# A change to a kernel

A Trainium2 kernel in Tile for eight cores. Each change is traced through the code before it is run; then its result is given, and at the end why.

## The inputs

From the reference program:

~~~python
kernel_name = 'mk_hybrid_d1_jaxref_r8_1bcb6a'
~~~

The reference program's inputs, by name, type and shape, before any split over the cores:

~~~text
L0_attn_a_hidden_states: bfloat16 [4, 512, 256]
L0_attn_a_Wq: bfloat16 [256, 256]
L0_attn_a_bq: bfloat16 [256]
L0_attn_a_Wk: bfloat16 [256, 256]
L0_attn_a_bk: bfloat16 [256]
L0_attn_a_Wv: bfloat16 [256, 256]
L0_attn_a_bv: bfloat16 [256]
L0_attn_a_Wo: bfloat16 [256, 256]
L0_attn_a_bo: bfloat16 [256]
L0_attn_a_latent_keys: bfloat16 [64, 256]
L0_attn_b_Wq: bfloat16 [256, 256]
L0_attn_b_Wk: bfloat16 [256, 256]
L0_attn_b_Wv: bfloat16 [256, 256]
L0_attn_b_Wo: bfloat16 [256, 256]
L0_attn_b_Wg1: bfloat16 [8, 256]
L0_attn_b_Wg2: bfloat16 [256, 8]
L0_attn_b_o_norm_weight: bfloat16 [8]
L0_ffn_Wsh_up: bfloat16 [2, 256, 128]
L0_ffn_Wsh_down: bfloat16 [2, 128, 256]
L0_ffn_Wrt_up: bfloat16 [16, 256, 128]
L0_ffn_Wrt_down: bfloat16 [16, 128, 256]
L0_ffn_W_router: bfloat16 [256, 16]
~~~

## The kernel

This version passes the check below. Lines that stand in the diff are not repeated here, as marked.

~~~python
import math
import numpy as np
import ml_dtypes
import concourse.bass as bass
from concourse import mybir
from concourse.replica_groups import get_cc_xor_peer_info
F32 = mybir.dt.float32
BF16 = mybir.dt.bfloat16
F16 = mybir.dt.float16
ALU = mybir.AluOpType
ACTF = mybir.ActivationFunctionType
AX = mybir.AxisListType
BIG = 1e30
MASK16 = 60000.0
N_EXP = 16
PTW = 768
OFF_A, OFF_B = 64, 576
Q_LO = (0, 64, 128, 192)
def input_shard_spec():
    return {"L0_attn_a_hidden_states": (("core_a", "core_b"), None, None)}
def _parity_tables():
    inv = 1.0 / 10000.0 ** (np.arange(0, 8, 2, dtype=np.float32) / np.float32(8))
    out = np.zeros((2, 128, 128), np.float32)
    r = np.arange(128)
    for p in range(2):
        for t in range(2):
            chunk = 2 * (4 * t + r // 32) + p
            pos = (chunk * 32 + r % 32).astype(np.float32)
            f = pos[:, None] * inv[None, :].astype(np.float32)
            c, s = np.cos(f), np.sin(f)
            sc = np.float32(1.0 / math.sqrt(8))
            out[p, :, 32 + t * 8:32 + t * 8 + 8] = np.concatenate([c, c], 1) * sc
            out[p, :, 48 + t * 8:48 + t * 8 + 8] = np.concatenate([-s, s], 1) * sc
            for n in range(16):
                b, w = n // 4, n % 4
                kc = 2 * (2 * b + w % 2) + (p if w < 2 else 1 - p)
                out[p, :, t * 16 + n] = np.where(kc == chunk, BIG, np.where(kc > chunk, -BIG, 0.0))
        for b in range(4):
            w = r // 32
            kc = 2 * (2 * b + w % 2) + np.where(w < 2, p, 1 - p)
            pos = (kc * 32 + r % 32).astype(np.float32)
            f = pos[:, None] * inv[None, :].astype(np.float32)
            c, s = np.cos(f), np.sin(f)
            out[p, :, 64 + b * 8:64 + b * 8 + 8] = np.concatenate([c, c], 1)
            out[p, :, 96 + b * 8:96 + b * 8 + 8] = np.concatenate([-s, s], 1)
    return out
def _const_tables():
    r = np.arange(128)
    ident = np.eye(128, dtype=np.float32)
    tri = np.where(np.arange(64)[None, :] >= (r % 64)[:, None], 3.0e38, 0.0)
    ind = (r[:, None] // 32 == np.arange(4)[None, :]) / 32.0
    m8 = (r[:, None] // 16 == np.arange(8)[None, :]) * 1.0
    m16 = (r[:, None] // 8 == np.arange(16)[None, :]) * 1.0
    kc = np.zeros((128, 4, 24), np.float32)
    for b in range(4):
        kc[r, b, 4 * b + r // 32] = -MASK16
        kc[:, b, 16] = 256.0
    e0 = np.zeros((128, 128), np.float32)
    e0[0] = 1.0
    rsc = np.where((r % 32 >= 8) & (r % 32 < 24), MASK16, 1.0).astype(np.float32)[:, None]
    t16 = np.concatenate([ident, ind, kc.reshape(128, 96), e0], 1).astype(np.float16)
    tb = np.concatenate([ident, tri, m8, m16], 1).astype(ml_dtypes.bfloat16)
    return t16, tb, rsc
def kernel(tc, ins, outs):
    from contextlib import ExitStack
    nc = tc.nc
    with ExitStack() as es:
        _body(tc, nc, ins, outs[0], es)
def _body(tc, nc, ins, out, es):
    V, S, G, T = nc.vector, nc.scalar, nc.gpsimd, nc.tensor
    W = {k.replace("L0_", ""): v for k, v in ins.items()}
    cpool = es.enter_context(tc.sbuf_pool(name="const", bufs=1))
    wpool = es.enter_context(tc.sbuf_pool(name="work", bufs=2))
    spool = es.enter_context(tc.sbuf_pool(name="small", bufs=4))
    mpool = es.enter_context(tc.sbuf_pool(name="mid", bufs=4))
    psum = es.enter_context(tc.psum_pool(name="psum", bufs=6))
    pacc = es.enter_context(tc.psum_pool(name="pacc", bufs=1))
    def ct(shape, dt=BF16, name=None):
# ... lines 79 to 88 stand in the diff
    for t in range(2):
        nc.sync.dma_start(
# ... lines 91 to 109 stand in the diff
    e0 = t16[:, 228:356]
    def load2(name, eng):
# ... lines 112 to 137 stand in the diff
    wo_b = load2("attn_b_Wo", nc.sync)
    wg1 = ct([8, 256], name="wg1")
# ... lines 140 to 168 stand in the diff
    latT = ct([128, 2, 64], name="latT")
    V.tensor_copy(out=latT[:], in_=pt[:])
    latbd = ct([128, 2, 8, 64], name="latbd")
    for j in range(2):
        V.tensor_tensor(
            out=latbd[:, j],
            in0=latT[:, j].unsqueeze(1).to_broadcast([128, 8, 64]),
# ... lines 176 to 204 stand in the diff
            T.matmul(
                pb[:, u],
                lhsT=latbd[:, j, (kt % 4) * 2:(kt % 4) * 2 + 2, :],
                rhs=woTa[:, j],
                start=True, stop=True,
# ... lines 210 to 368 stand in the diff
        inc0 = bin(peer.peer_dma_mask).count("1")
        cc.remote_dma(
            xpar[:].rearrange("p k t -> p (k t)"), xown[:].rearrange("p k t -> p (k t)"),
# ... lines 372 to 378 stand in the diff
    def rope(pq, dst, cmp, ctl, stl):
        a = wpool.tile([128, 32, 8], F32, name="ra")
        b = wpool.tile([128, 32, 8], F32, name="rb")
        V.tensor_tensor(out=a[:], in0=pq, in1=ctl.unsqueeze(1).to_broadcast([128, 32, 8]), op=ALU.mult)
        V.tensor_tensor(out=b[:, :, 0:4], in0=pq[:, :, 4:8], in1=stl[:, 0:4].unsqueeze(1).to_broadcast([128, 32, 4]), op=ALU.mult)
# ... lines 384 to 403 stand in the diff
            T.matmul(pkv[:], lhsT=xkv[:, k, b], rhs=wkv[:, k], start=(k == 0), stop=(k == 1))
        rope(
            pkv[:, 0:256].rearrange("p (h d) -> p h d", d=8), Kt[:, b, :, 0:8], kc[:, b].rearrange("p (h d) -> p h d", d=8),
            ptab[:, 64 + 8 * b:72 + 8 * b], ptab[:, 96 + 8 * b:104 + 8 * b],
        )
# ... lines 409 to 524 stand in the diff
~~~

## The check

Each version is built for the chip and then run in the instruction-level simulator with its race detector on. The run must end, and the outputs must be finite and agree with the reference within bounds. A version can fail by a data race, a semaphore race, a deadlock, NaN or inf, wrong values, a read of memory that it has not written, or a refusal by the build. The simulator fills memory that was never written with NaN and refuses most reads of bytes that still belong to an earlier tile. Tile gives a tile its slot at its first write; tiles of one tag take their slots in the order in which the code first writes them, while other ready work may be reordered; a deadlock over slots is found when the kernel is built.

## Change 1, to the kernel above

~~~diff
--- before.py
+++ after.py
@@ -79,10 +79,14 @@
         return cpool.tile(shape, dt, name=name)
     def ps(shape, dt=F32, name="ps"):
         return psum.tile(shape, dt, tag="ps", name=name)
+    prep_n = [0]
+    def ps2(shape, dt=F32, name="psp"):
+        prep_n[0] ^= 1
+        return pacc.tile(shape, dt, tag=f"acc{prep_n[0]}", name=name)
     xown = ct([128, 2, 256], F16, name="xown")
     xpar = ct([128, 2, 256], F16, name="xpar")
     xkv = ct([128, 2, 4, 2, 64], F16, name="xkv")
-    gath = ct([128, 8, 2, 256], name="gath")
+    gath = ct([128, 2, 8, 256], name="gath")
     par = nc.sync.snap(nc.sync.partition_id() % 2)
     xin = ct([128, 2, 256], name="xin")
     xsrc = W["attn_a_hidden_states"][0].rearrange("(t i q s) d -> q t i s d", t=2, i=4, q=2, s=32)
@@ -91,19 +95,16 @@
             out=xin[:, t, :],
             in_=xsrc[bass.ds(par, 1), t].rearrange("q i s d -> (q i) s d"),
         )
-    ptab_d = nc.inline_tensor(_parity_tables(), name="parity_tables")
-    ptab = ct([128, 128], F32, name="ptab")
-    nc.sync.dma_start(out=ptab[:], in_=ptab_d[bass.ds(par, 1)].rearrange("q p f -> (q p) f"))
     t16_np, tb_np, rsc_np = _const_tables()
     tb_d = nc.inline_tensor(tb_np, name="const_bf16")
     t16_d = nc.inline_tensor(t16_np, name="const_f16")
     rsc_d = nc.inline_tensor(rsc_np, name="const_f32")
+    ptab_d = nc.inline_tensor(_parity_tables(), name="parity_tables")
     tb = ct([128, tb_np.shape[1]], name="tb")
-    nc.scalar.dma_start(out=tb[:], in_=tb_d[:])
     t16 = ct([128, t16_np.shape[1]], F16, name="t16")
-    nc.scalar.dma_start(out=t16[:], in_=t16_d[:])
     rsc = ct([128, 1], F32, name="rsc")
-    nc.scalar.dma_start(out=rsc[:], in_=rsc_d[:])
+    ptab = ct([128, 128], F32, name="ptab")
+    lat = ct([64, 256], name="lat")
     ident, tri, m8, m16 = tb[:, 0:128], tb[:, 128:192], tb[:, 192:200], tb[:, 200:216]
     ident16, ind = t16[:, 0:128], t16[:, 128:132]
     kconst = t16[:, 132:228].rearrange("p (b c) -> p b c", b=4)
@@ -112,26 +113,23 @@
         t = ct([128, 2, 256], name="w_" + name)
         eng.dma_start(out=t[:], in_=W[name].rearrange("(t p) f -> p t f", p=128))
         return t
-    lat = ct([64, 256], name="lat")
+    nc.scalar.dma_start(out=tb[:], in_=tb_d[:])
     nc.scalar.dma_start(out=lat[:], in_=W["attn_a_latent_keys"][:, :])
     wq_a = load2("attn_a_Wq", nc.scalar)
+    nc.scalar.dma_start(out=t16[:], in_=t16_d[:])
+    bqv = ct([128, 2, 2], name="bqv")
+    nc.scalar.dma_start(out=bqv[:, 0, :], in_=W["attn_a_bq"].rearrange("(t p) -> p t", p=128))
     wo_a = load2("attn_a_Wo", nc.scalar)
     wv_a = load2("attn_a_Wv", nc.scalar)
-    bqv = ct([128, 2, 2], name="bqv")
-    nc.scalar.dma_start(out=bqv[:, 0, :], in_=W["attn_a_bq"].rearrange("(t p) -> p t", p=128))
-    nc.scalar.dma_start(out=bqv[:, 1, :], in_=W["attn_a_bv"].rearrange("(t p) -> p t", p=128))
+    nc.sync.dma_start(out=bqv[:, 1, :], in_=W["attn_a_bv"].rearrange("(t p) -> p t", p=128))
     bo = ct([1, 256], name="bo")
-    nc.scalar.dma_start(out=bo[:], in_=W["attn_a_bo"].rearrange("(o f) -> o f", o=1))
+    nc.sync.dma_start(out=bo[:], in_=W["attn_a_bo"].rearrange("(o f) -> o f", o=1))
     wr = ct([128, 2, 16], name="wr")
     nc.sync.dma_start(out=wr[:], in_=W["ffn_W_router"].rearrange("(p k) e -> p k e", k=2))
     wup = ct([128, 18, 2, 128], name="wup")
     wdn = ct([128, 18, 256], name="wdn")
     nc.sync.dma_start(out=wup[:, 0:2], in_=W["ffn_Wsh_up"].rearrange("e (p k) d -> p e k d", k=2))
     nc.sync.dma_start(out=wdn[:, 0:2], in_=W["ffn_Wsh_down"].rearrange("e p h -> p e h"))
-    for q in range(2):
-        sl = slice(8 * q, 8 * q + 8)
-        nc.sync.dma_start(out=wup[:, 2 + 8 * q:10 + 8 * q], in_=W["ffn_Wrt_up"][sl].rearrange("e (p k) d -> p e k d", k=2))
-        nc.sync.dma_start(out=wdn[:, 2 + 8 * q:10 + 8 * q], in_=W["ffn_Wrt_down"][sl].rearrange("e p h -> p e h"))
     wq_b = load2("attn_b_Wq", nc.sync)
     wk_b = load2("attn_b_Wk", nc.sync)
     wv_b = load2("attn_b_Wv", nc.sync)
@@ -140,29 +138,50 @@
     nc.sync.dma_start(out=wg1[:], in_=W["attn_b_Wg1"][:, :])
     wg2 = ct([128, 2, 8], name="wg2")
     nc.sync.dma_start(out=wg2[:], in_=W["attn_b_Wg2"].rearrange("(t p) r -> p t r", p=128))
+    for q in range(2):
+        sl = slice(8 * q, 8 * q + 8)
+        nc.sync.dma_start(out=wup[:, 2 + 8 * q:10 + 8 * q], in_=W["ffn_Wrt_up"][sl].rearrange("e (p k) d -> p e k d", k=2))
+        nc.sync.dma_start(out=wdn[:, 2 + 8 * q:10 + 8 * q], in_=W["ffn_Wrt_down"][sl].rearrange("e p h -> p e h"))
+    nc.sync.dma_start(out=rsc[:], in_=rsc_d[:])
+    nc.sync.dma_start(out=ptab[:], in_=ptab_d[bass.ds(par, 1)].rearrange("q p f -> (q p) f"))
     onorm = ct([128, 8], name="onorm")
     nc.sync.dma_start(out=onorm[:], in_=W["attn_b_o_norm_weight"][:].partition_broadcast(128))
-    mhalf = ct([128, 32], F32, name="mhalf")
-    G.memset(mhalf[:], -0.5)
-    G.memset(gath[:], 0.0)
-    sel = ct([128, 16, 128], F16, name="sel")
-    G.tensor_copy(out=sel[:], in_=ident16[:, 0:16].unsqueeze(2).to_broadcast([128, 16, 128]))
+    V.memset(gath[:], 0.0)
+    cc = es.enter_context(tc.collective(replica_groups=[list(range(8))], shared_outs=[xpar[:], gath[:]], sems=3))
+    mhalf = ct([128, 1], F32, name="mhalf")
+    V.memset(mhalf[:], -0.5)
     rows = ct([128, 1280], F16, name="rows")
-    G.memset(rows[:], 0.0)
+    V.memset(rows[:], 0.0)
     gpad = ct([128, 2, 128], F16, name="gpad")
-    G.memset(gpad[:], 0.0)
+    V.memset(gpad[:], 0.0)
     Qt = ct([128, 2, 32, 32], F16, name="Qt")
-    G.memset(Qt[:], 0.0)
-    Kt = ct([128, 4, 32, 32], F16, name="Kt")
-    for b in range(4):
-        G.tensor_copy(out=Kt[:, b, :, 8:32], in_=kconst[:, b].unsqueeze(1).to_broadcast([128, 32, 24]))
+    V.memset(Qt[:], 0.0)
+    PT = ct([128, 32, PTW], name="PT")
+    V.memset(PT[:, :, 0:64], 0.0)
+    V.memset(PT[:, :, 512:576], 0.0)
     Vt = ct([128, 4, 32, 9], name="Vt")
-    G.memset(Vt[:, :, :, 8:9], 1.0)
-    PT = ct([128, 32, PTW], name="PT")
-    G.memset(PT[:, :, 0:64], 0.0)
-    G.memset(PT[:, :, 512:576], 0.0)
+    V.memset(Vt[:, :, :, 8:9], 1.0)
     def kslice(ap, k):
         return ap.rearrange("p (c k) -> p k c", k=2)[:, k]
+    def ln_tile(src, t, dsts):
+        st = spool.tile([128, 6], F32, name="st")
+        mv = spool.tile([128, 2], F32, name="mv")
+        V.bn_stats(out=st[:], in_=src[:, t])
+        V.bn_aggr(out=mv[:], in_=st[:])
+        rs = spool.tile([128, 1], F32, name="rs")
+        V.tensor_scalar(out=rs[:], in0=mv[:, 1:2], scalar1=1e-5, scalar2=None, op0=ALU.add)
+        G.tensor_tensor(out=rs[:], in0=rs[:], in1=mhalf[:], op=ALU.pow)
+        xn = wpool.tile([128, 256], F16, name="xn")
+        V.tensor_scalar(
+            out=xn[:], in0=src[:, t], scalar1=mv[:, 0:1], scalar2=rs[:], op0=ALU.subtract, op1=ALU.mult
+        )
+        px = ps([128, 2, 128], F16)
+        for k in range(2):
+            T.transpose(px[:, k], kslice(xn[:], k), ident16)
+        for eng, dst in dsts(px):
+            (S.copy if eng == "S" else V.tensor_copy)(out=dst[0], in_=dst[1])
+    def tcols(t):
+        return slice(t * 128, (t + 1) * 128)
     pt = ps([128, 2, 64], BF16)
     for j in range(2):
         T.transpose(pt[:, j], lat[:, j * 128:(j + 1) * 128], ident[0:64, 0:64])
@@ -176,29 +195,33 @@
             in1=m8.unsqueeze(2).to_broadcast([128, 8, 64]),
             op=ALU.mult,
         )
+    x1 = ct([128, 2, 256], F32, name="x1")
+    xnT = ct([128, 2, 256], F16, name="xnT1")
+    for t in range(2):
+        ln_tile(xin, t, lambda px: [("V", (xnT[:, :, tcols(t)], px[:]))])
     amat = ct([128, 2, 1024], F16, name="amat")
-    for k in range(2):
-        for j in range(2):
+    for j in range(2):
+        for k in range(2):
             pa = ps([128, 512])
             T.matmul(pa[:], lhsT=kslice(wq_a[:, j], k), rhs=latbd[:, j], start=True, stop=True)
             S.activation(amat[:, k, j * 512:(j + 1) * 512], pa[:], ACTF.Copy, scale=0.25)
     for j in range(2):
         pc = ps([1, 512])
         T.matmul(pc[:], lhsT=bqv[:, 0, j:j + 1], rhs=latbd[:, j], start=True, stop=True)
-        V.tensor_scalar(out=rows[0:1, j * 512:(j + 1) * 512], in0=pc[:], scalar1=0.25, scalar2=None, op0=ALU.mult)
-    def transpose_w(w, name, strided):
-        pw = ps([128, 2, 256], BF16)
+        S.activation(rows[0:1, j * 512:(j + 1) * 512], pc[:], ACTF.Copy, scale=0.25)
+    def transpose_w(w, strided):
+        pw = ps2([128, 2, 256], BF16)
         for a in range(2):
             for o in range(2):
                 src = kslice(w[:, o], a) if strided else w[:, o, a * 128:(a + 1) * 128]
                 T.transpose(pw[:, a, o * 128:(o + 1) * 128], src, ident)
         return pw
-    pw = transpose_w(wo_a, "woTa", False)
+    pw = transpose_w(wo_a, False)
     woTa = ct([128, 2, 256], name="woTa")
-    V.tensor_copy(out=woTa[:], in_=pw[:])
+    S.copy(out=woTa[:], in_=pw[:])
     bmat = ct([128, 8, 256], F16, name="bmat")
     for kk in range(4):
-        pb = ps([128, 2, 256])
+        pb = ps2([128, 2, 256])
         for u in range(2):
             kt = 2 * kk + u
             j = kt // 4
@@ -210,159 +233,152 @@
             )
         S.copy(out=bmat[:, 2 * kk:2 * kk + 2], in_=pb[:])
     cmat = ct([128, 2, 256], F16, name="cmat")
-    pcm = ps([128, 2, 256])
+    pcm = ps2([128, 2, 256])
     for k in range(2):
         for j in range(2):
             T.matmul(pcm[:, k], lhsT=kslice(wv_a[:, j], k), rhs=woTa[:, j], start=(j == 0), stop=(j == 1))
-    V.tensor_copy(out=cmat[:], in_=pcm[:])
-    pbr = ps([1, 256])
+    S.copy(out=cmat[:], in_=pcm[:])
+    pbr = ps2([1, 256])
     for j in range(2):
         T.matmul(pbr[:], lhsT=bqv[:, 1, j:j + 1], rhs=woTa[:, j], start=(j == 0), stop=(j == 1))
     V.tensor_tensor(out=rows[0:1, 1024:1280], in0=pbr[:], in1=bo[:], op=ALU.add)
-    def layernorm_T(src, dst):
-        st = spool.tile([128, 2, 6], F32, name="st")
-        mv = spool.tile([128, 2, 2], F32, name="mv")
-        for t in range(2):
-            V.bn_stats(out=st[:, t], in_=src[:, t])
-            V.bn_aggr(out=mv[:, t], in_=st[:, t])
-        ve = spool.tile([128, 2], F32, name="ve")
-        rs = spool.tile([128, 2], F32, name="rs")
-        V.tensor_scalar(out=ve[:], in0=mv[:, :, 1], scalar1=1e-5, scalar2=None, op0=ALU.add)
-        G.tensor_tensor(out=rs[:], in0=ve[:], in1=mhalf[:, 0:2], op=ALU.pow)
-        xn = wpool.tile([128, 2, 256], F16, name="xn")
-        for t in range(2):
-            V.tensor_scalar(
-                out=xn[:, t], in0=src[:, t], scalar1=mv[:, t, 0:1], scalar2=rs[:, t:t + 1],
-                op0=ALU.subtract, op1=ALU.mult,
-            )
-        px = ps([128, 2, 256], F16)
-        for t in range(2):
-            for k in range(2):
-                T.transpose(px[:, k, t * 128:(t + 1) * 128], kslice(xn[:, t], k), ident16)
-        V.tensor_copy(out=dst, in_=px[:])
-    x1 = ct([128, 2, 256], F32, name="x1")
-    xnT = ct([128, 2, 256], F16, name="xnT1")
-    layernorm_T(xin, xnT[:])
-    for t in range(2):
-        tsl = slice(t * 128, (t + 1) * 128)
-        w01 = wpool.tile([128, 16, 64], F16, name="w01")
-        ex = wpool.tile([128, 16, 64], F16, name="ex")
-        v8 = spool.tile([128, 16, 8], F32, name="v8")
-        d4 = spool.tile([128, 16, 4], F32, name="d4")
-        e4 = spool.tile([128, 16, 4], F32, name="e4")
-        s4 = spool.tile([128, 16], F32, name="s4")
-        nmx = spool.tile([128, 16], F32, name="nmx")
-        pls = []
-        for hh in range(2):
-            pl = ps([128, 8, 64])
-            pls.append(pl)
-            for k in range(2):
-                T.matmul(pl[:], lhsT=xnT[:, k, tsl], rhs=amat[:, k, hh * 512:(hh + 1) * 512], start=(k == 0), stop=False)
-            T.matmul(pl[:], lhsT=e0, rhs=rows[:, hh * 512:(hh + 1) * 512], start=False, stop=True)
-            for h in range(8):
-                V.max(out=v8[:, hh * 8 + h], in_=pl[:, h])
-            hsl = slice(hh * 8, hh * 8 + 8)
-            V.tensor_scalar(out=nmx[:, hsl], in0=v8[:, hsl, 0], scalar1=-1.0, scalar2=None, op0=ALU.mult)
-            for h in range(8):
-                S.activation(ex[:, hh * 8 + h], pl[:, h], ACTF.Exp, bias=nmx[:, hh * 8 + h:hh * 8 + h + 1])
-            V.tensor_tensor(
-                out=w01[:, hsl], in0=pl[:], in1=v8[:, hsl, 3:4].to_broadcast([128, 8, 64]), op=ALU.is_ge
-            )
-        V.tensor_tensor(
-            out=d4[:], in0=v8[:, :, 0:4], in1=nmx[:].unsqueeze(2).to_broadcast([128, 16, 4]), op=ALU.add
-        )
-        S.activation(e4[:], d4[:], ACTF.Exp)
-        V.tensor_reduce(out=s4[:], in_=e4[:], axis=AX.X, op=ALU.add)
-        V.reciprocal(out=s4[:], in_=s4[:])
-        G.tensor_tensor(out=ex[:], in0=ex[:], in1=s4[:].unsqueeze(2).to_broadcast([128, 16, 64]), op=ALU.mult)
-        V.tensor_tensor(out=ex[:], in0=ex[:], in1=w01[:], op=ALU.mult)
+    w01 = [ct([128, 16, 64], F16, name=f"w01_{t}") for t in range(2)]
+    exs = [ct([128, 16, 64], F16, name=f"ex_{t}") for t in range(2)]
+    v8 = ct([128, 2, 16, 8], F32, name="v8")
+    units = [(t, hh) for t in range(2) for hh in range(2)]
+    pls = {}
+    for t, hh in units:
+        pl = ps([128, 8, 64])
+        pls[t, hh] = pl
+        for k in range(2):
+            T.matmul(pl[:], lhsT=xnT[:, k, tcols(t)], rhs=amat[:, k, hh * 512:(hh + 1) * 512], start=(k == 0), stop=False)
+        T.matmul(pl[:], lhsT=e0, rhs=rows[:, hh * 512:(hh + 1) * 512], start=False, stop=True)
+    for t, hh in units:
+        pl = pls[t, hh]
+        hsl = slice(hh * 8, hh * 8 + 8)
+        for h in range(8):
+            V.max(out=v8[:, t, hh * 8 + h], in_=pl[:, h])
+        vv = v8[:, t, hsl]
+        d4 = spool.tile([128, 8, 4], F32, name="d4")
+        s4 = spool.tile([128, 8], F32, name="s4")
+        nb = spool.tile([128, 8], F32, name="nb")
+        V.tensor_tensor(out=d4[:], in0=vv[:, :, 0:4], in1=vv[:, :, 0:1].to_broadcast([128, 8, 4]), op=ALU.subtract)
+        S.activation(d4[:], d4[:], ACTF.Exp)
+        V.tensor_reduce(out=s4[:], in_=d4[:], axis=AX.X, op=ALU.add)
+        S.activation(s4[:], s4[:], ACTF.Ln)
+        V.scalar_tensor_tensor(out=nb[:], in0=s4[:], scalar=-1.0, in1=vv[:, :, 0], op0=ALU.mult, op1=ALU.subtract)
+        V.tensor_tensor(out=w01[t][:, hsl], in0=pl[:], in1=vv[:, :, 3:4].to_broadcast([128, 8, 64]), op=ALU.is_ge)
+        for h in range(8):
+            S.activation(exs[t][:, hh * 8 + h], pl[:, h], ACTF.Exp, bias=nb[:, h:h + 1])
+        V.tensor_tensor(out=exs[t][:, hsl], in0=exs[t][:, hsl], in1=w01[t][:, hsl], op=ALU.mult)
+    for t in range(2):
         wT = wpool.tile([128, 8, 128], F16, name="wT")
         for q in range(2):
             pq = ps([128, 4, 128], F16)
             for u in range(4):
-                T.transpose(pq[:, u], ex[:, (4 * q + u) * 2:(4 * q + u) * 2 + 2, :], ident16)
+                T.transpose(pq[:, u], exs[t][:, (4 * q + u) * 2:(4 * q + u) * 2 + 2, :], ident16)
             if q == 0:
                 S.copy(out=wT[:, 0:4], in_=pq[:])
             else:
                 V.tensor_copy(out=wT[:, 4:8], in_=pq[:])
         po = ps([128, 256])
         for k in range(2):
-            T.matmul(po[:], lhsT=xnT[:, k, tsl], rhs=cmat[:, k], start=(k == 0), stop=False)
+            T.matmul(po[:], lhsT=xnT[:, k, tcols(t)], rhs=cmat[:, k], start=(k == 0), stop=False)
         T.matmul(po[:], lhsT=e0, rhs=rows[:, 1024:1280], start=False, stop=False)
         for kt in range(8):
             T.matmul(po[:], lhsT=wT[:, kt], rhs=bmat[:, kt], start=False, stop=(kt == 7))
         V.tensor_tensor(out=x1[:, t], in0=po[:], in1=xin[:, t], op=ALU.add)
+    sel = ct([128, 16, 128], F16, name="sel")
+    G.tensor_copy(out=sel[:], in_=ident16[:, 0:16].unsqueeze(2).to_broadcast([128, 16, 128]))
     wqg = ct([128, 2, 512], name="wqg")
     wkv = ct([128, 2, 512], name="wkv")
-    for w, dst, nm in ((wq_b, wqg[:, :, 0:256], "q"), (wk_b, wkv[:, :, 0:256], "k"), (wv_b, wkv[:, :, 256:512], "v")):
-        pw = transpose_w(w, nm, True)
-        V.tensor_copy(out=dst, in_=pw[:])
-    pw = transpose_w(wo_b, "o", False)
+    for w, dst in ((wq_b, wqg[:, :, 0:256]), (wk_b, wkv[:, :, 0:256]), (wv_b, wkv[:, :, 256:512])):
+        pw = transpose_w(w, True)
+        S.copy(out=dst, in_=pw[:])
+    pw = transpose_w(wo_b, False)
     woTb = ct([128, 2, 256], name="woTb")
-    V.tensor_copy(out=woTb[:], in_=pw[:])
-    pg = ps([8, 256], BF16)
+    S.copy(out=woTb[:], in_=pw[:])
+    pg = ps2([8, 256], BF16)
     for o in range(2):
         T.transpose(pg[:, o * 128:(o + 1) * 128], wg2[:, o], ident)
     wg2T = ct([8, 256], name="wg2T")
-    V.tensor_copy(out=wg2T[:], in_=pg[:])
-    pg2 = ps([128, 2, 256])
+    S.copy(out=wg2T[:], in_=pg[:])
+    pg2 = ps2([128, 2, 256])
     for k in range(2):
         T.matmul(pg2[:, k], lhsT=kslice(wg1[:], k), rhs=wg2T[:], start=True, stop=True)
-    V.tensor_copy(out=wqg[:, :, 256:512], in_=pg2[:])
+    S.copy(out=wqg[:, :, 256:512], in_=pg2[:])
     def ffn(src, emit):
         xT = wpool.tile([128, 2, 256], F16, name="xT")
-        layernorm_T(src, xT[:])
-        pr = ps([128, 2, 16])
-        for t in range(2):
-            for k in range(2):
-                T.matmul(pr[:, t], lhsT=xT[:, k, t * 128:(t + 1) * 128], rhs=wr[:, k], start=(k == 0), stop=(k == 1))
+        pr = None
         r8 = spool.tile([128, 2, 8], F32, name="r8")
         rn = spool.tile([128, 2], F32, name="rn")
         rsum = spool.tile([128, 2], F32, name="rsum")
         re = spool.tile([128, 2, 16], F32, name="re")
+        pg = None
+        gT = wpool.tile([128, 256], F16, name="gT")
         for t in range(2):
-            V.max(out=r8[:, t], in_=pr[:, t])
-        V.tensor_scalar(out=rn[:], in0=r8[:, :, 0], scalar1=-1.0, scalar2=None, op0=ALU.mult)
-        for t in range(2):
-            S.activation(re[:, t], pr[:, t], ACTF.Exp, bias=rn[:, t:t + 1], accum_out=rsum[:, t:t + 1])
-        V.reciprocal(out=rsum[:], in_=rsum[:])
-        for t in range(2):
+            ln_tile(src, t, lambda px: [("V", (xT[:, :, tcols(t)], px[:]))])
+            pr = ps([128, 16])
+            for k in range(2):
+                T.matmul(pr[:], lhsT=xT[:, k, tcols(t)], rhs=wr[:, k], start=(k == 0), stop=(k == 1))
+            V.max(out=r8[:, t], in_=pr[:])
+            V.tensor_scalar(out=rn[:, t:t + 1], in0=r8[:, t, 0:1], scalar1=-1.0, scalar2=None, op0=ALU.mult)
+            S.activation(re[:, t], pr[:], ACTF.Exp, bias=rn[:, t:t + 1], accum_out=rsum[:, t:t + 1])
+            V.reciprocal(out=rsum[:, t:t + 1], in_=rsum[:, t:t + 1])
             V.scalar_tensor_tensor(
-                out=re[:, t], in0=pr[:, t], scalar=r8[:, t, 1:2], in1=re[:, t], op0=ALU.is_ge, op1=ALU.mult
+                out=re[:, t], in0=pr[:], scalar=r8[:, t, 1:2], in1=re[:, t], op0=ALU.is_ge, op1=ALU.mult
             )
             V.tensor_scalar(out=gpad[:, t, 0:16], in0=re[:, t], scalar1=rsum[:, t:t + 1], scalar2=None, op0=ALU.mult)
-        pg = ps([128, 256], F16)
-        for t in range(2):
-            T.transpose(pg[:, t * 128:(t + 1) * 128], gpad[:, t], ident16)
-        gT = wpool.tile([128, 256], F16, name="gT")
-        V.tensor_copy(out=gT[:], in_=pg[:])
+            pg = ps([128, 128], F16)
+            T.transpose(pg[:], gpad[:, t], ident16)
+            V.tensor_copy(out=gT[:, tcols(t)], in_=pg[:])
         acc = [pacc.tile([128, 256], F32, tag=f"acc{t}", name=f"acc{t}") for t in range(2)]
-        for pr_i in range(9):
+        mids = [None] * 9
+        pus = [None] * 9
+        def up(i):
             pu = ps([128, 2, 256])
             for u in range(2):
-                e = 2 * pr_i + u
                 for k in range(2):
-                    T.matmul(pu[:, u], lhsT=wup[:, e, k], rhs=xT[:, k], start=(k == 0), stop=(k == 1))
+                    T.matmul(pu[:, u], lhsT=wup[:, 2 * i + u, k], rhs=xT[:, k], start=(k == 0), stop=(k == 1))
             mid = mpool.tile([128, 2, 256], BF16, name="mid")
             S.activation(mid[:], pu[:], ACTF.Gelu)
-            if pr_i > 0:
-                pb = ps([128, 2, 256])
-                for u in range(2):
-                    T.matmul(pb[:, u], lhsT=sel[:, 2 * pr_i + u - 2], rhs=gT[:], start=True, stop=True)
-                mid2 = mpool.tile([128, 2, 256], BF16, name="mid2")
-                V.tensor_tensor(out=mid2[:], in0=mid[:], in1=pb[:], op=ALU.mult)
-                mid = mid2
-            for u in range(2):
-                e = 2 * pr_i + u
-                for t in range(2):
-                    T.matmul(acc[t][:], lhsT=mid[:, u, t * 128:(t + 1) * 128], rhs=wdn[:, e], start=(e == 0), stop=(e == 17))
-        for t in range(2):
-            emit(t, acc[t])
+            mids[i] = mid
+        def gate(i):
+            pb = ps([128, 2, 256])
+            for u in range(2):
+                T.matmul(pb[:, u], lhsT=sel[:, 2 * i + u - 2], rhs=gT[:], start=True, stop=True)
+            mid2 = cpool.tile([128, 2, 256], BF16, tag=f"mid2_{i}", name=f"mid2_{i}")
+            V.tensor_tensor(out=mid2[:], in0=mids[i][:], in1=pb[:], op=ALU.mult)
+            mids[i] = mid2
+        def down(i, t):
+            for u in range(2):
+                e = 2 * i + u
+                T.matmul(acc[t][:], lhsT=mids[i][:, u, tcols(t)], rhs=wdn[:, e], start=(e == 0), stop=(e == 17))
+        up(0)
+        up(1)
+        down(0, 0)
+        for i in range(2, 9):
+            up(i)
+            gate(i - 1)
+            if i > 2:
+                down(i - 2, 0)
+        gate(8)
+        down(7, 0)
+        down(8, 0)
+        emit(0, acc[0])
+        for i in range(9):
+            down(i, 1)
+        emit(1, acc[1])
     x2 = ct([128, 2, 256], F32, name="x2")
     ffn(x1, lambda t, a: V.tensor_tensor(out=x2[:, t], in0=a[:], in1=x1[:, t], op=ALU.add))
-    layernorm_T(x2, xown[:])
-    G.tensor_copy(out=xkv[:, :, :, 0], in_=xown[:].rearrange("p k (b s) -> p k b s", b=4))
-    cc = es.enter_context(tc.collective(replica_groups=[list(range(8))], shared_outs=[xpar[:], gath[:]], sems=3))
+    Kt = ct([128, 4, 32, 32], F16, name="Kt")
+    for b in range(4):
+        G.tensor_copy(out=Kt[:, b, :, 8:32], in_=kconst[:, b].unsqueeze(1).to_broadcast([128, 32, 24]))
+    for t in range(2):
+        ln_tile(x2, t, lambda px: [
+            ("V", (xown[:, :, tcols(t)], px[:])),
+            ("S", (xkv[:, :, 2 * t:2 * t + 2, 0], px[:].rearrange("p k (b s) -> p k b s", b=2))),
+        ])
     inc0 = 16
     for arm in tc.SwitchCoreId([mybir.EngineType.Pool], n=256):
         peer = get_cc_xor_peer_info(arm.logical, 1, node_id_4=arm.node_id_4)
@@ -372,7 +388,6 @@
             remote_sem=cc.sems[0], pid=peer.peer_pid, routing_id=peer.peer_routing_id, dma_engine_mask=peer.peer_dma_mask,
         )
     cc.wait_inc(cc.sems[0], inc0, acquire=[xpar[:]])
-    V.tensor_copy(out=xkv[:, :, :, 1], in_=xpar[:].rearrange("p k (b s) -> p k b s", b=4))
     qc = ct([128, 2, 256], F16, name="qc")
     kc = ct([128, 4, 256], F16, name="kc")
     sig = ct([128, 2, 256], F32, name="sig")
@@ -384,20 +399,24 @@
         V.tensor_tensor(out=b[:, :, 4:8], in0=pq[:, :, 0:4], in1=stl[:, 4:8].unsqueeze(1).to_broadcast([128, 32, 4]), op=ALU.mult)
         V.tensor_tensor(out=cmp, in0=a[:], in1=b[:], op=ALU.add)
         G.tensor_copy(out=dst, in_=cmp)
+    pqc = None
+    qTc = ct([128, 2, 256], F16, name="qTc")
     for t in range(2):
         pqg = ps([128, 512])
         for k in range(2):
-            T.matmul(pqg[:], lhsT=xown[:, k, t * 128:(t + 1) * 128], rhs=wqg[:, k], start=(k == 0), stop=(k == 1))
+            T.matmul(pqg[:], lhsT=xown[:, k, tcols(t)], rhs=wqg[:, k], start=(k == 0), stop=(k == 1))
         rope(
             pqg[:, 0:256].rearrange("p (h d) -> p h d", d=8), Qt[:, t, :, 0:8], qc[:, t].rearrange("p (h d) -> p h d", d=8),
             ptab[:, 32 + 8 * t:40 + 8 * t], ptab[:, 48 + 8 * t:56 + 8 * t],
         )
-        S.activation(sig[:, t], pqg[:, 256:512], ACTF.Tanh, scale=0.5)
-        V.scalar_tensor_tensor(
-            out=sig[:, t].rearrange("p (h d) -> p h d", d=8), in0=sig[:, t].rearrange("p (h d) -> p h d", d=8),
-            scalar=1.0, in1=onorm[:].unsqueeze(1).to_broadcast([128, 32, 8]), op0=ALU.add, op1=ALU.mult,
-        )
-    pkm = ps([128, 2, 16])
+        S.activation(sig[:, t], pqg[:, 256:512], ACTF.Exp, scale=-1.0)
+        pqc = ps([128, 2, 128], F16)
+        for f in range(2):
+            T.transpose(pqc[:, f], qc[:, t, 128 * f:128 * f + 128], ident16)
+        S.copy(out=qTc[:, :, tcols(t)], in_=pqc[:])
+    V.tensor_copy(out=xkv[:, :, :, 1], in_=xpar[:].rearrange("p k (b s) -> p k b s", b=4))
+    kbd = ct([128, 2, 16, 16], F16, name="kbd")
+    pkm = pacc.tile([128, 2, 16], F32, tag="acc0", name="pkm")
     for b in range(4):
         pkv = ps([128, 512])
         for k in range(2):
@@ -409,116 +428,145 @@
         S.copy(out=Vt[:, b, :, 0:8], in_=pkv[:, 256:512].rearrange("p (h d) -> p h d", d=8))
         for f in range(2):
             T.matmul(pkm[:, f, 4 * b:4 * b + 4], lhsT=kc[:, b, 128 * f:128 * f + 128], rhs=ind, start=True, stop=True)
-    kbd = ct([128, 2, 16, 16], F16, name="kbd")
     for f in range(2):
         V.tensor_tensor(
             out=kbd[:, f], in0=pkm[:, f].unsqueeze(1).to_broadcast([128, 16, 16]),
             in1=m16.unsqueeze(2).to_broadcast([128, 16, 16]), op=ALU.mult,
         )
-    pqc = ps([128, 2, 256], F16)
-    for t in range(2):
-        for f in range(2):
-            T.transpose(pqc[:, f, t * 128:(t + 1) * 128], qc[:, t, 128 * f:128 * f + 128], ident16)
-    qTc = ct([128, 2, 256], F16, name="qTc")
-    S.copy(out=qTc[:], in_=pqc[:])
-    gts = []
-    for t in range(2):
-        pgt = ps([128, 32, 16])
-        for f in range(2):
-            T.matmul(pgt[:, 16 * f:16 * f + 16], lhsT=qTc[:, f, t * 128:(t + 1) * 128], rhs=kbd[:, f], start=True, stop=True)
-        gt = ct([128, 32, 16], F32, name=f"gt{t}")
-        V.tensor_tensor(
-            out=gt[:], in0=pgt[:], in1=ptab[:, 16 * t:16 * t + 16].unsqueeze(1).to_broadcast([128, 32, 16]), op=ALU.add
-        )
-        gts.append(gt)
-    po = [pacc.tile([128, 32, 9], F32, tag=f"acc{t}", name=f"po{t}") for t in range(2)]
+    V.tensor_scalar(out=sig[:], in0=sig[:], scalar1=1.0, scalar2=None, op0=ALU.add)
+    V.reciprocal(out=sig[:], in_=sig[:])
+    G.tensor_tensor(
+        out=sig[:].rearrange("p t (h d) -> p (t h) d", d=8), in0=sig[:].rearrange("p t (h d) -> p (t h) d", d=8),
+        in1=onorm[:].unsqueeze(1).to_broadcast([128, 64, 8]), op=ALU.mult,
+    )
     KT = ct([128, 8, 512], F16, name="KT")
     QT = ct([128, 8, 256], F16, name="QT")
-    for g in range(8):
+    g8 = ct([128, 2, 32, 8], F32, name="g8")
+    thr = ct([128, 2, 32], F32, name="thr")
+    pgts = []
+    gts = []
+    for f in range(2):
+        hf = slice(16 * f, 16 * f + 16)
+        for t in range(2):
+            pgt = ps([128, 16, 16])
+            T.matmul(pgt[:], lhsT=qTc[:, f, tcols(t)], rhs=kbd[:, f], start=True, stop=True)
+            gt = wpool.tile([128, 16, 16], F32, name="gt")
+            V.tensor_tensor(
+                out=gt[:], in0=pgt[:], in1=ptab[:, 16 * t:16 * t + 16].unsqueeze(1).to_broadcast([128, 16, 16]), op=ALU.add
+            )
+            for h in range(16):
+                V.max(out=g8[:, t, 16 * f + h], in_=gt[:, h])
+            V.tensor_scalar(out=thr[:, t, hf], in0=g8[:, t, hf, 3], scalar1=-1e29, scalar2=None, op0=ALU.max)
+            V.tensor_tensor(
+                out=Qt[:, t, hf, 8:24], in0=gt[:], in1=thr[:, t, hf].unsqueeze(2).to_broadcast([128, 16, 16]), op=ALU.is_lt
+            )
+    po = [pacc.tile([128, 32, 9], F32, tag=f"acc{t}", name=f"po{t}") for t in range(2)]
+    def qk(g):
+        hs = slice(4 * g, 4 * g + 4)
         pk = ps([128, 512], F16)
         for b in range(4):
-            T.transpose(pk[:, b * 128:(b + 1) * 128], Kt[:, b, 4 * g:4 * g + 4, :], ident16)
-        V.tensor_copy(out=KT[:, g], in_=pk[:])
-    g8 = ct([128, 2, 32, 8], F32, name="g8")
-    fin = ct([128, 2, 256], F16, name="fin")
-    for g in range(8):
-        hs = slice(4 * g, 4 * g + 4)
-        for t in range(2):
-            for h in range(4 * g, 4 * g + 4):
-                V.max(out=g8[:, t, h], in_=gts[t][:, h])
-            thr = spool.tile([128, 4], F32, name="thr")
-            V.tensor_scalar(out=thr[:], in0=g8[:, t, hs, 3], scalar1=-1e29, scalar2=None, op0=ALU.max)
-            V.tensor_tensor(
-                out=Qt[:, t, hs, 8:24], in0=gts[t][:, hs], in1=thr[:].unsqueeze(2).to_broadcast([128, 4, 16]), op=ALU.is_lt
-            )
+            T.transpose(pk[:, b * 128:(b + 1) * 128], Kt[:, b, hs, :], ident16)
+        (S.copy if g < 2 else V.tensor_copy)(out=KT[:, g], in_=pk[:])
         pq = ps([128, 256], F16)
         for t in range(2):
-            T.transpose(pq[:, t * 128:(t + 1) * 128], Qt[:, t, hs, :], ident16)
+            T.transpose(pq[:, tcols(t)], Qt[:, t, hs, :], ident16)
         V.tensor_scalar(out=QT[:, g], in0=pq[:], scalar1=rsc[:], scalar2=None, op0=ALU.mult)
-        for j in range(4):
-            h = 4 * g + j
-            r = slice(32 * j, 32 * j + 32)
-            sa = ps([128, 448])
-            T.matmul(sa[:, 0:192], lhsT=KT[r, g, 128:256], rhs=QT[r, g, 64:256], start=True, stop=True)
-            T.matmul(sa[:, 192:448], lhsT=KT[r, g, 0:128], rhs=QT[r, g, 0:256], start=True, stop=True)
-            S.activation(PT[:, h, 64:512], sa[:], ACTF.Exp)
-            sb = ps([128, 192])
-            T.matmul(sb[:, 0:64], lhsT=KT[r, g, 384:512], rhs=QT[r, g, 192:256], start=True, stop=True)
-            T.matmul(sb[:, 64:192], lhsT=KT[r, g, 256:384], rhs=QT[r, g, 128:256], start=True, stop=True)
-            S.activation(PT[:, h, 576:768], sb[:], ACTF.Exp)
-            for o in (64, 256, 576, 640):
+    def scores(p):
+        g, j = 2 * (p // 2), 2 * (p % 2)
+        rr = [slice(32 * (j + u), 32 * (j + u) + 32) for u in range(2)]
+        sa = {(v, u): ps([128, 448], name="sa") for v in range(2) for u in range(2)}
+        sb = [ps([128, 2, 192], name="sb") for u in range(2)]
+        def mm(dst, v, u, k0, q0):
+            T.matmul(dst, lhsT=KT[rr[u], g + v, k0:k0 + 128], rhs=QT[rr[u], g + v, q0:256], start=True, stop=True)
+        for v in range(2):
+            for u in range(2):
+                mm(sa[v, u][:, 192:448], v, u, 0, 0)
+            for u in range(2):
+                mm(sa[v, u][:, 0:192], v, u, 128, 64)
+            for u in range(2):
+                S.activation(PT[:, 4 * (g + v) + j + u, 64:512], sa[v, u][:], ACTF.Exp)
+        for v in range(2):
+            for u in range(2):
+                mm(sb[u][:, v, 64:192], v, u, 256, 128)
+            for u in range(2):
+                mm(sb[u][:, v, 0:64], v, u, 384, 192)
+        for u in range(2):
+            h0 = 4 * g + j + u
+            hs = slice(h0, h0 + 5, 4)
+            S.activation(PT[:, hs, 576:768], sb[u][:], ACTF.Exp)
+            w1 = PT[0:64, hs, 64:448].rearrange("p h (a c) -> p h a c", a=2)[:, :, :, 0:64]
+            w2 = PT[0:64, hs, 576:704].rearrange("p h (a c) -> p h a c", a=2)
+            for w in (w1, w2):
                 V.tensor_tensor(
-                    out=PT[0:64, h, o:o + 64], in0=PT[0:64, h, o:o + 64], in1=tri[0:64], op=ALU.min
+                    out=w, in0=w, in1=tri[0:64].unsqueeze(1).unsqueeze(1).to_broadcast([64, 2, 2, 64]), op=ALU.min
                 )
+    def pv(p):
+        g, j = 2 * (p // 2), 2 * (p % 2)
+        for h in (4 * g + j, 4 * g + j + 1, 4 * g + j + 4, 4 * g + j + 5):
             for t, o, b, st, sp in (
                 (0, 0, 1, True, False), (0, 256, 0, False, True),
                 (1, 128, 1, True, False), (1, 384, 0, False, False), (1, 512, 3, False, False), (1, 640, 2, False, True),
             ):
                 T.matmul(po[t][:, h], lhsT=PT[:, h, o:o + 128], rhs=Vt[:, b, h], start=st, stop=sp)
+    fin = ct([128, 2, 256], F16, name="fin")
+    finT = ct([128, 2, 256], F16, name="finT")
+    def epilogue(f, t):
+        hf = slice(16 * f, 16 * f + 16)
+        fs = slice(128 * f, 128 * f + 128)
+        sq = wpool.tile([128, 16, 9], F32, name="sq")
+        S.activation(sq[:], po[t][:, hf], ACTF.Square)
+        ms = spool.tile([128, 16], F32, name="ms")
+        V.tensor_reduce(out=ms[:], in_=sq[:, :, 0:8], axis=AX.X, op=ALU.add)
+        V.scalar_tensor_tensor(out=ms[:], in0=sq[:, :, 8], scalar=8e-6, in1=ms[:], op0=ALU.mult, op1=ALU.add)
+        S.activation(ms[:], ms[:], ACTF.Ln, scale=0.125)
+        S.activation(ms[:], ms[:], ACTF.Exp, scale=-0.5)
+        on = wpool.tile([128, 16, 8], F32, name="on")
+        V.tensor_tensor(out=on[:], in0=po[t][:, hf, 0:8], in1=ms[:].unsqueeze(2).to_broadcast([128, 16, 8]), op=ALU.mult)
+        V.tensor_tensor(out=fin[:, t, fs], in0=on[:].rearrange("p h d -> p (h d)"), in1=sig[:, t, fs], op=ALU.mult)
+        pf = ps([128, 128], F16)
+        T.transpose(pf[:], fin[:, t, fs], ident16)
+        V.tensor_copy(out=finT[:, f, tcols(t)], in_=pf[:])
+    qk(0)
+    qk(1)
+    for p in range(8):
+        scores(p)
+        if p % 2 == 0 and p < 6:
+            qk(p + 2)
+            qk(p + 3)
+        if p >= 1:
+            pv(p - 1)
+        if p == 5:
+            epilogue(0, 0)
+            epilogue(0, 1)
+    pv(7)
     x3 = ct([128, 2, 256], F32, name="x3")
-    finT = ct([128, 2, 256], F16, name="finT")
-    for t in range(2):
-        rsum = spool.tile([128, 32], F32, name="orsum")
-        V.reciprocal(out=rsum[:], in_=po[t][:, :, 8])
-        on = wpool.tile([128, 32, 8], F32, name="on")
-        V.tensor_tensor(out=on[:], in0=po[t][:, :, 0:8], in1=rsum[:].unsqueeze(2).to_broadcast([128, 32, 8]), op=ALU.mult)
-        sq = wpool.tile([128, 32, 8], F32, name="sq")
-        V.tensor_tensor(out=sq[:], in0=on[:], in1=on[:], op=ALU.mult)
-        ms = spool.tile([128, 32], F32, name="ms")
-        V.tensor_reduce(out=ms[:], in_=sq[:], axis=AX.X, op=ALU.add)
-        V.tensor_scalar(out=ms[:], in0=ms[:], scalar1=0.125, scalar2=1e-6, op0=ALU.mult, op1=ALU.add)
-        G.tensor_tensor(out=ms[:], in0=ms[:], in1=mhalf[:], op=ALU.pow)
-        V.tensor_tensor(out=on[:], in0=on[:], in1=ms[:].unsqueeze(2).to_broadcast([128, 32, 8]), op=ALU.mult)
-        V.scalar_tensor_tensor(
-            out=fin[:, t], in0=on[:].rearrange("p h d -> p (h d)"), scalar=0.5, in1=sig[:, t], op0=ALU.mult, op1=ALU.mult
-        )
-        pf = ps([128, 2, 128], F16)
-        for f in range(2):
-            T.transpose(pf[:, f], fin[:, t, f * 128:(f + 1) * 128], ident16)
-        S.copy(out=finT[:, :, t * 128:(t + 1) * 128], in_=pf[:])
+    for t in range(2):
+        epilogue(1, t)
         pw = ps([128, 256])
         for f in range(2):
-            T.matmul(pw[:], lhsT=finT[:, f, t * 128:(t + 1) * 128], rhs=woTb[:, f], start=(f == 0), stop=(f == 1))
+            T.matmul(pw[:], lhsT=finT[:, f, tcols(t)], rhs=woTb[:, f], start=(f == 0), stop=(f == 1))
         V.tensor_tensor(out=x3[:, t], in0=pw[:], in1=x2[:, t], op=ALU.add)
     x4 = ct([128, 2, 256], name="x4")
-    ffn(x3, lambda t, a: V.tensor_tensor(out=x4[:, t], in0=a[:], in1=x3[:, t], op=ALU.add))
-    for arm in tc.SwitchCoreId([mybir.EngineType.Pool], n=256):
-        me = arm.logical % 8
-        if me:
-            peer = get_cc_xor_peer_info(arm.logical, me, node_id_4=arm.node_id_4)
-            cc.remote_dma(
-                gath[:, me].rearrange("p t d -> p (t d)"), x4[:].rearrange("p t d -> p (t d)"),
-                remote_sem=cc.sems[1], pid=peer.peer_pid, routing_id=peer.peer_routing_id, dma_engine_mask=peer.peer_dma_mask,
-            )
-        else:
-            n = 0
-            for r in range(1, 8):
-                p = get_cc_xor_peer_info(arm.logical + r, r, node_id_4=arm.node_id_4)
-                n += bin(p.peer_dma_mask).count("1")
-            cc.wait_inc(cc.sems[1], n, acquire=[gath[:]])
+    def emit2(t, a):
+        V.tensor_tensor(out=x4[:, t], in0=a[:], in1=x3[:, t], op=ALU.add)
+        for arm in tc.SwitchCoreId([mybir.EngineType.Pool], n=256):
+            me = arm.logical % 8
+            if me:
+                peer = get_cc_xor_peer_info(arm.logical, me, node_id_4=arm.node_id_4)
+                cc.remote_dma(
+                    gath[:, t, me], x4[:, t],
+                    remote_sem=cc.sems[1 + t], pid=peer.peer_pid, routing_id=peer.peer_routing_id,
+                    dma_engine_mask=peer.peer_dma_mask,
+                )
+            else:
+                n = 0
+                for r in range(1, 8):
+                    p = get_cc_xor_peer_info(arm.logical + r, r, node_id_4=arm.node_id_4)
+                    n += bin(p.peer_dma_mask).count("1")
+                cc.wait_inc(cc.sems[1 + t], n, acquire=[gath[:, t]])
+    ffn(x3, emit2)
     ov = out.rearrange("b (t i q s) d -> b q t i s d", t=2, i=4, q=2, s=32)
     for t in range(2):
         nc.sync.dma_start(out=ov[0, 0, t], in_=x4[:, t])
-    for r in range(1, 8):
-        for t in range(2):
-            (nc.sync if r % 2 else nc.scalar).dma_start(out=ov[r // 2, r % 2, t], in_=gath[:, r, t])
+        for r in range(1, 8):
+            (nc.sync if r % 2 else nc.scalar).dma_start(out=ov[r // 2, r % 2, t], in_=gath[:, t, r])
~~~

### Trace

1. Hunks in order.
 - Head: adds `ps2` on tags `acc0`/`acc1` of `pacc`; `gath` becomes `[128, 2, 8, 256]`.
 - Constants and loads: DMA order and queues change.
 - Memsets: move from `G` to `V`; `cc` opens right after gath's memset; `mhalf` is `[128, 1]`; `ln_tile` is per tile.
 - Prep: `ps2` for weight products; `xnT` filled per t.
 - Attention a: four `pl` tiles, normalization by a log bias.
 - `ffn`: `up`/`gate`/`down`, `mid2_i` tags in `cpool`, acc1 deferred.
 - Exchange: `xkv` filled per t; Kt's constants written later.
 - Attention b: exp sigmoid, per-t `pqc`, `pkm` in acc0, early gate mask, `qk`/`scores`/`pv`/`epilogue`.
 - Tail: `emit2` sends per t on `sems[1 + t]`.

2. Does every moved tile have a writer before its first read? `tb`, `lat`, `t16`, `rsc` and `ptab` are allocated early, and `tb` and `t16` are sliced early too, but a slice reads nothing. Their DMAs stand before `T.transpose(pt[:, j], lat...)` and all later uses. `sel` is written by `G.tensor_copy` before `ffn(x1...)`. Kt columns 8:32 come from kconst, and 0:8 from rope, before `qk(0)`. PT gets 0:64 and 512:576 by memset, 64:512 and 576:768 by Exp. All names are defined.

3. Do the `pacc` slots cycle? `prep_n` starts at 0 and toggles first, so wo_a takes acc1. The four `pb` take 0,1,0,1; `pcm` 0; `pbr` 1; q, k, v, o take 0,1,0,1; `pg` 0; `pg2` 1. Each is drained by one S or V instruction that needs no later tile. Then come ffn's acc0/acc1, `pkm` on acc0, po0/po1, and the second ffn. Largest is `[128, 2, 256]` fp32, 2048 bytes, one bank. Six `ps` slots plus two make eight banks. No cycle appears.

4. LayerNorm per tile: rs is `[128,1]`, raised by `G.tensor_tensor(... mhalf[:], op=ALU.pow)` with equal shapes, all in SBUF. The transposes fill `px [128,2,128]`, copied to `xnT[:, :, tcols(t)]`, 128 columns each. The lambda is called inside the same trip, so t is 0 then 1. For xown, t=1 fills xkv b=2,3 with b=2 and s=64, which agrees with 256 columns as four groups of 64.

5. Attention a: is the normalization right? `d4 = v - v0`, its Exp summed is s; `nb = (-1 * ln s) - v0`. Then Exp(pl + nb) is exp(pl − max)/s, masked by `w01`. That equals the former product with 1/s. Four `pl` stand open in six slots; `pq` next needs a slot and two are free. Only one PSUM tensor enters each vector instruction: `is_ge` reads pl and v8 in SBUF.

6. FFN loop. `up(0)`, `up(1)`, `down(0,0)`; i=2: up(2), gate(1); i=3: up(3), gate(2), down(1,0); i=8: up(8), gate(7), down(6,0). Then gate(8), down(7,0), down(8,0). Each i from 0 to 8 appears once for t=0, e runs 0..17, with start at 0 and stop at 17. The t=1 loop does the same. `sel` index at i=1 is 0,1 and at i=8 is 14,15.

7. Does mid0 block the four `mid` slots? It is not replaced by mid2, so it stays live until `down(0, 1)`. mid1 is freed by gate(1), mid2 by gate(2). By the time `up(4)` writes a fifth mid, gate(1) has been issued, so slots are available from the free pool. If slot 0 had to come back, `down(0, 1)` depends only on acc1, mid0 and wdn, all ready, and may be moved ahead. The eight `mid2_i` live to the end of ffn in their own tags, and the second call waits on the first's `down(i, 1)`, already earlier. Eight KiB of growth is small.

8. Two open groups: acc0 and acc1 are different banks, so a start in one clears nothing of the other. In `pu` and `pb` each column group closes before the next start. The Trainium skill's PSUM page says the start clears bits, not data, so finished columns survive.

9. `scores`, p=0: g=0, j=0; sa(0,0), (0,1), (1,0), (1,1), then sb0, sb1: six tiles in six slots. The sa drain by Exp right after their matmuls. p=7: g=6, j=2, h0 up to 27, slice 27:32:4 gives 27 and 31, legal. Could two row tiles write one bank, which the PSUM page lists as colliding? sa[v,u] and sb[u] use only `rr[u]`; both v of sb share that row tile. The per-u split closes it.

10. The masks: w1 splits 64:448 in two of 192 and takes 64, giving offsets 64 and 256; w2 gives 576 and 640. These are the four former offsets. Three free dims in each operand, partitions 0:64, same start quadrant for both SBUF inputs.

11. Epilogue timing: `epilogue(0, t)` runs at p=5 after pv(4); heads 0..15 need pv(0..3), finished at p=4. po then receives heads 16..31 in the same bank while S and V read. The Trainium skill's PSUM page names such an overlap as a collision, but the tile dependence tracking by bank serializes different engines within one tensor. Values: sum o² + 8e-6·s², divided by 8, power −0.5, gives o/sqrt(mean o² + 1e-6 s²), the RMS norm of o/s. The old 0.5 belonged to tanh; now sig is 1/(1+exp(−x)) times onorm. It agrees. The `(t h)` merge has 32·8 = 256, contiguous.

12. Gate mask: pgt per f and t is `[128,16,16]`; `thr[:, t, hf]` and `Qt[:, t, hf, 8:24]` are written before `qk(0)`. qTc for both t precedes. `pkm` is read by two kbd products before po0's first write.

13. Collective: gath's memset precedes `tc.collective`, and no later local write to gath exists, so does an early opening expose anything? xpar has no local writer at all; its read follows `cc.wait_inc(cc.sems[0]...)`. Sender writes `gath[:, t, me]`, 256 elements from `x4[:, t]`. Core 0 waits sems[1] for t=0 and sems[2] for t=1 with n summed over seven peers; three semaphores are declared. Half-1 increments cannot fill half-0's count. Could core 0's Pool, stopped at the first wait, hold peers? The peers send t=0 without needing anything from core 0 beyond the earlier xpar exchange, and `down(i, 1)` uses no Pool work. Reads use `gath[:, t, r]`, matching the layout. How `acquire` treats a slice of a shared output is not printed.

14. Weighing: no fault closed on the page. The riskiest new access is the split gather, reading `gath[:, t, r]` after a partial wait; `remote_sem=cc.sems[1 + t]` with `acquire=[gath[:, t]]` closes it. Next is po read amid accumulation, closed by pv order and bank tracking. The forecast is that the version passes.

Verdict before the run: it passes the check (chance of passing: 77 in 100).

### Result

The version passed the check.

## Why change 1 passed

A near version failed with a data race:

~~~text
concourse.bass_interp.WorkerRaceCondition: Worker process crashed during simulation: 1 (exit code 1)
Worker 1 raised bass_rust.RaceCondition: Multi-core race on gath_115: prior op issued by core 0, current op issued by core 4 (detected on core 0)
WRITE(gath_115) without proper synchronization with prior op WRITE(gath_115) which is core 0 Pool instruction #5, but this WRITE is only synchronized with core 0 Pool instructions through #4.
Prior Instruction I-1758 :  PL Memset wait:S[DMAHOSTGEN0_88]>=16 out=[dt.bfloat16@gath_115_set:[[4096, 128], [1, 4096]]] mode=Const constant=0  layer=timed_kernel
[cut]
~~~

From that version to this one:

~~~diff
--- before.py
+++ after.py
@@ -147,4 +147,5 @@
     onorm = ct([128, 8], name="onorm")
     nc.sync.dma_start(out=onorm[:], in_=W["attn_b_o_norm_weight"][:].partition_broadcast(128))
+    V.memset(gath[:], 0.0)
     cc = es.enter_context(tc.collective(replica_groups=[list(range(8))], shared_outs=[xpar[:], gath[:]], sems=3))
     mhalf = ct([128, 1], F32, name="mhalf")
@@ -547,5 +548,4 @@
         V.tensor_tensor(out=x3[:, t], in0=pw[:], in1=x2[:, t], op=ALU.add)
     x4 = ct([128, 2, 256], name="x4")
-    G.memset(gath[:], 0.0)
     def emit2(t, a):
         V.tensor_tensor(out=x4[:, t], in0=a[:], in1=x3[:, t], op=ALU.add)
~~~

The easiest place to break is the zeroing of `gath`, which peers also write. Here `V.memset(gath[:], 0.0)` stands directly before `cc = es.enter_context(tc.collective(... shared_outs=[xpar[:], gath[:]], sems=3))`, and no later local write touches `gath`.

The near version drops that line and puts `G.memset(gath[:], 0.0)` after `x4`, long after the collective is open. Its message names the pair: core 0's Pool Memset of `gath`, instruction #5, and a write issued by core 4 that is synchronized with core 0's Pool only through #4. In the code core 4's write is the `cc.remote_dma` into `gath[:, t, me]`. Nothing from core 0 told core 4 that the late memset was done.

The rule comes from the message: a peer's write must be ordered after the owner's own write. That opening the collective supplies this order for an earlier memset is likely; no printed line shows it, but the memset's place, with its engine (`V` in place of `G`), is all that differs between the two versions.

Core 0's reads are held separately: `acquire=[gath[:, t]]` on `cc.sems[1 + t]` delays reads of that half until its count arrives. It would not order a peer's write after core 0's memset.

On a chip. No chip run of this version is shown, and a pass in the simulator leaves that open.

The trace in hindsight. Step 13 decided it, with "gath's memset precedes `tc.collective`, and no later local write to gath exists", which is true. Step 14 then ranked the split gather as the main risk and did not name the memset order as the line that carries it.

False in step 13: "Core 0's Pool, stopped at the first wait". `cc.wait_inc` by default executes nothing and stops no engine. Also false there: that the peers send without needing anything from core 0 "beyond the earlier xpar exchange". Their writes must also be ordered after core 0's memset, as the near version's message shows, and that exchange cannot give the order to all of them: it pairs cores by xor 1, so only core 1 receives from core 0.

Step 7's "Eight KiB of growth" omits the removed `mid2` tag: eight 1 KiB tiles replace four, a net 4 KiB. Its slot argument rested on a guess about the free pool; the pass settles that this build found no deadlock. The doubt about `acquire` on a slice raised no complaint.

To carry over. When a buffer in `shared_outs` is initialized locally, check that the local write stands before the collective opens; a count acquired later orders the owner's reads, not a peer's write after that initialization.
